# A change to a kernel

A Trainium2 kernel in raw Bass. Each change is traced through the code before it is run; then its result is given, and at the end why.

## The inputs

From the reference program:

~~~python
kernel_name = 'mk_early_fusion_embed_d1_tok_img2048_r4_a52673'
~~~

The reference program's inputs, by name, type and shape:

~~~text
x: float32 [16, 64, 64, 2]
x_txt: int32 [16, 128]
L0_tok_A: float32 [64, 64, 64, 2]
L0_tok_B: float32 [64, 64, 2]
L0_tok_log_dt: float32 [64, 1]
L0_txt_catid_time_matrix: float32 [168, 512]
L0_attn_W_in: float32 [2192, 512]
L0_attn_conv_w: float32 [1152, 4]
L0_attn_conv_b: float32 [1152]
L0_attn_dt_bias: float32 [16]
L0_attn_A_log: float32 [16]
L0_attn_D: float32 [16]
L0_attn_norm_w: float32 [1024]
L0_attn_W_out: float32 [512, 1024]
L0_ffn_gate_weight: float32 [32, 512]
L0_ffn_gate_up_proj: float32 [32, 384, 512]
L0_ffn_down_proj: float32 [32, 512, 192]
L0_ffn_similarity: float32 [32, 32]
~~~

## The kernel

This version passes the check below. Parts that the changes do not touch are left out, as marked.

~~~python
import concourse.bass as bass
from concourse import mybir
from contextlib import ExitStack
FP32 = mybir.dt.float32
BF16 = mybir.dt.bfloat16
I32 = mybir.dt.int32
U32 = mybir.dt.uint32
ALU = mybir.AluOpType
ACT = mybir.ActivationFunctionType
AX = mybir.AxisListType
P = 128
class Scope:
    def __init__(self, nc, ctx, tag):
        self.nc, self.ctx, self.tag = nc, ctx, tag
    def sb(self, name, shape, dt=FP32):
        return self.ctx.enter_context(self.nc.sbuf_tensor(f"{self.tag}_{name}", shape, dt))
    def bank(self, name, shape):
        return self.ctx.enter_context(self.nc.psum_tensor(f"{self.tag}_{name}", shape, FP32))
    def sem(self, name):
        return self.ctx.enter_context(self.nc.semaphore(f"{self.tag}_{name}"))
class Chain:
    def __init__(self, engine, sem):
        self.engine, self.sem, self.n = engine, sem, 0
    def mark(self, ins):
        ins.then_inc(self.sem, 1)
        self.n += 1
        return self.n
    def wait(self, n=None):
        self.engine.wait_ge(self.sem, self.n if n is None else n)
    def step(self, ins):
        self.mark(ins)
        self.wait()
    def restart(self):
        self.wait()
        self.engine.sem_clear(self.sem)
        self.n = 0
# ... lines 37 to 39 left out
TOK_H, TOK_N, TOK_C, TOK_L = 64, 64, 16, 512
GH = 4
GROUPS = 4
TOK_ITERS = TOK_H // (GH * GROUPS)
VCOLS = 128
UROWS = TOK_L // VCOLS
UCOLS = UROWS * TOK_C
R_SQ, R_F8, R_DA, R_POW, R_U0, R_U1, R_OUT = 0, 3, 4, 5, 12, 13, 14
# ... lines 48 to 53 stand in the diff
        pe.append(("mm", r))
        if r in TURNED:
# ... lines 56 to 71 left out
            act += [("p", r), ("z", r)]
        if r in (R_U0, R_U1):
# ... lines 74 to 80 stand in the diff
        u_raw = s.sb("u_raw", [P, NHEAD, P])
        v_raw = s.sb("v_raw", [P, NHEAD, P])
# ... lines 83 to 95 left out
        ident = s.sb("ident", [P, P])
# ... lines 97 to 99 left out
        consts = s.sem("consts")
# ... lines 101 to 117 left out
        slots = [(it, r, g) for it in range(TOK_ITERS) for r in range(ROUNDS) for g in range(GROUPS)]
# ... lines 119 to 122 left out
        with nc.Block() as block:
            @block.sync
            def _(sp):
                sp.dma_start(hdt[:], d_ldt).then_inc(params_in, 16)
                sp.dma_start(b_all[:], d_b).then_inc(params_in, 16)
                sp.dma_start(c_all[:], d_c).then_inc(params_in, 16)
                for it in range(TOK_ITERS):
                    for g in range(GROUPS):
                        h0, k0 = it * NHEAD + g * GH, g * GH
                        if it:
# ... lines 133 to 138 stand in the diff
                        sp.wait_ge(dve_done[g], dve_at(it, "o", R_OUT))
                        sp.dma_start(d_h1[:, h0:h0 + GH, :], oo[:, g]).then_inc(out_done[g], 16)
# ... lines 141 to 143 left out
            def _(pool):
                nc.gpsimd.memset(ident[:], 0.0).then_inc(consts, 1)
                nc.gpsimd.memset(sgn_c[:], 1.0).then_inc(consts, 1)
                pool.wait_ge(consts, 2)
                nc.gpsimd.affine_select(out=ident[:], in_=ident[:], compare_op=ALU.not_equal, fill=1.0,
                                        base=0, pattern=[[-1, P]], channel_multiplier=1).then_inc(consts, 1)
# ... lines 150 to 155 left out
                def scaled(it, g):
# ... lines 157 to 161 left out
                    for dst, src, hs in ((x, u_raw, hs_u), (xt, v_raw, hs_v)):
                        nc.gpsimd.tensor_tensor(
                            halves(dst[:, g]), halves(src[:, k0:k0 + GH, :]),
                            hs[:, h0:h0 + GH, :].unsqueeze(3).to_broadcast([P, GH, 2, TOK_N]), ALU.mult).then_inc(x_ready[g], 1)
                def sums(it, g):
                    pool.wait_ge(act_done[g], act_at(it, "z", R_U0))
                    if it:
# ... lines 169 to 180 stand in the diff
            def _(pe):
                mm, tr = nc.tensor.matmul, nc.tensor.transpose
                pe.wait_ge(consts, 4)
# ... lines 184 to 235 left out
            def _(dve):
# ... lines 237 to 239 left out
                top, low = slice(0, TOK_N), slice(TOK_N, P)
# ... lines 241 to 246 stand in the diff
                    f = w[:, g, :, P:2 * P]
                    if r == 0:
                        dve.wait_ge(pe_done[g], pe_at(it, "mm", r))
# ... lines 250 to 276 left out
                for n, (it, r, g) in enumerate(slots):
# ... lines 278 to 289 stand in the diff
                    if r == R_F8:
                        act.wait_ge(pe_done[g], pe_at(it, "mm", r))
                        nc.scalar.copy(pt[:, g], bank(g, 0, P)).then_inc(act_done[g], 1)
                    if R_POW <= r <= R_U0:
                        m = m_of(r)
                        act.wait_ge(pe_done[g], pe_at(it, "mm", r))
                        nc.scalar.copy(w[:, g, :, 0:P], bank(g, 0, P)).then_inc(act_done[g], 1)
                        n = m if r < R_U0 else 1
                        nc.scalar.copy(w[:, g, :, P + m:P + m + n], bank(g, P, P + n)).then_inc(act_done[g], 1)
                    if r == R_POW:
                        if it:
                            act.wait_ge(pe_done[g], pe_at(it - 1, "mm", R_OUT))
                        nc.scalar.activation(
                            uu[:, g, :, 0:TOK_C],
                            c_all[:, h0 * TOK_C:(h0 + GH) * TOK_C].rearrange("p (h c) -> p h c", c=TOK_C),
                            ACT.Copy, scale=sgn_c[:]).then_inc(act_done[g], 1)
                    if r == R_U0:
                        nc.scalar.copy(uu[:, g, :, TOK_C:2 * TOK_C], bank(g, P + 16, P + 16 + TOK_C)).then_inc(act_done[g], 1)
                    if r == R_U1:
                        act.wait_ge(pe_done[g], pe_at(it, "mm", r))
                        nc.scalar.copy(uu[:, g, :, 2 * TOK_C:4 * TOK_C], bank(g, 0, 2 * TOK_C)).then_inc(act_done[g], 1)
                def turned(it, r, g):
                    h0 = it * NHEAD + g * GH
                    act.wait_ge(pe_done[g], pe_at(it, "turn", r))
                    nc.scalar.copy(pt[:, g], bank(g, 0, P)).then_inc(act_done[g], 1)
                    if r == R_DA:
# ... lines 316 to 321 stand in the diff
KD = D // P
SLOTS = 168
SEQ_TOK, SEQ_TXT = 64, 128
SEQ = SEQ_TOK + SEQ_TXT
BATCH = 16
D_IN = 1024
MI = D_IN // P
NH, HP, NS = 16, 64, 64
TAPS = 4
PAD = TAPS - 1
COL_Z, COL_X, COL_B = 0, D_IN, 2 * D_IN
COL_DT, COL_C = COL_B + NS, COL_B + NS + NH
PROJ = COL_C + NS
TB, TC = MI, MI + 1
EPS = 1e-5
E, TOPK, PRIM = 32, 8, 4
SEC = TOPK - PRIM
TOKENS = BATCH * SEQ
ROWS = TOKENS + P
XW = D + E
EXP_TILES = TOKENS // P
SLOT_COLS = E * EXP_TILES + 1
# ... lines 344 to 462 stand in the diff
N_CONV = len(CONV_TILES)
BLK = SEQ_TOK
N_BLK = SEQ // BLK
S0 = P
S1 = SEQ - S0
# ... lines 468 to 471 left out
def ring_order():
    order = []
    for i in range(-1, PAIRS):
# ... lines 475 to 481 left out
        if i >= 0:
            order += [("o", i, j) for j in range(N_BLK)]
# ... lines 484 to 514 stand in the diff
        yb = s.sb("yb", [P, MI, N_BLK, 2, BLK])
# ... lines 516 to 522 stand in the diff
        m0 = s.sb("m0", [P, 2, NH, SEQ])
# ... lines 524 to 542 stand in the diff
        top = s.sb("top", [P, 3, TOPK])
# ... lines 544 to 556 left out
        posi = s.sb("posi", [P, 3, TOPK], I32)
# ... lines 558 to 569 stand in the diff
        ps_q = s.bank("ps_q", [P, D])
        g_main = ps_g[:, 0:2 * SEQ].rearrange("p (b t) -> p b t", b=2)
        g_tail = ps_g[:, 2 * SEQ:2 * SEQ + S1]
# ... lines 573 to 590 stand in the diff
        id_done = s.sem("id_done")
# ... lines 592 to 602 left out
        z_done = s.sem("z_done")
# ... lines 604 to 636 left out
        scat = s.sem("scat")
# ... lines 638 to 644 stand in the diff
            return place[kind, i, k] + 1
# ... lines 646 to 648 left out
            return 0 <= n < PAIRS
# ... lines 650 to 684 stand in the diff
                        if pairs(n + 1):
                            sp.wait_ge(tr_done, n + 1)
                            load_tokens(n + 1)
                        sp.wait_ge(td_in_done, n + 1)
                        sp.dma_start(a["cum"].rearrange("b h t -> h b t"), td_in[0:NH]).then_inc(cum_out, 16)
# ... lines 690 to 698 left out
                    if pairs(r):
                        sp.wait_ge(mk_done, r + 1)
                        store(x2, x2_out, "xg", r)
                    if pairs(i):
                        sp.wait_ge(res_done, i * 3 + 3)
                        store(hres[i % 2], h_out, "out", i)
                sp.wait_ge(h_out, PAIRS * 96)
# ... lines 706 to 742 stand in the diff
                    pool.indirect_dma_start(out=dst, out_offset=None, in_=a[table], in_offset=off,
                                            bounds_check=SLOTS - 1).then_inc(sem, 16)
                def norm_tokens(i):
                    pool.wait_ge(ve_done, i + 1)
                    nc.gpsimd.tensor_tensor(rstd1[:], ve1[:], mhalf[:, 0:1], ALU.pow).then_inc(rstd_done, 1)
                def project_text(i):
                    if i:
                        pool.wait_ge(ring_pe, made("z", i - 1, MI - 1))
# ... lines 751 to 775 left out
                def fill_lists(first, last):
                    for q in range(first, last):
                        j, k = q // TOPK, q % TOPK
                        pool.indirect_dma_start(
                            out=a["slots"], out_offset=bass.IndirectOffsetOnAxis(ap=slot[:, j, k:k + 1], axis=0),
                            in_=toki[:, j:j + 1], in_offset=None,
# ... lines 782 to 788 stand in the diff
                    if pairs(i):
# ... lines 790 to 806 left out
                    if pairs(i):
                        pool.wait_ge(ve2_done, i + 1)
                        nc.gpsimd.tensor_tensor(rstd[:], ve[:], mhalf[:], ALU.pow).then_inc(rstd2_done, 1)
                    if pairs(n + 1):
                        norm_tokens(n + 1)
# ... lines 812 to 814 left out
                fill_lists(8, 24)
# ... lines 816 to 823 stand in the diff
                    return bank(kind, i, k)[:, 0:2 * SEQ].rearrange("p (b t) -> p b t", b=2)
                def first_tap(i, kind, k, m):
                    src = halves(kind, i, k)
                    rows = P if m < MI else NS
                    if m == TB:
                        nc.scalar.copy(dtr[:], src[NS:NS + NH]).then_inc(dtr_done, 1)
                    nc.scalar.activation(xa[0:rows, m], src[0:rows], ACT.Identity, bias=cb[0:rows, m:m + 1],
                                         scale=cw[0:rows, m, TAPS - 1:TAPS]).then_inc(id_done, 1)
# ... lines 832 to 849 left out
                for i in range(-1, PAIRS + 1):
# ... lines 851 to 885 left out
                    if pairs(n):
# ... lines 887 to 889 left out
                        for c in range(2, N_CONV):
# ... lines 891 to 893 left out
                        decays(n, 1)
# ... lines 895 to 902 stand in the diff
                        was, j, q = uses[u]
                        if was == "bc":
                            pe.wait_ge(conv_done, j * N_CONV + q + 1)
                        elif was == "x":
                            pe.wait_ge(conv_done, j * N_CONV + 2 + q + 1)
                        elif was == "z":
                            pe.wait_ge(z_done, j * MI + q + 1)
# ... lines 910 to 926 left out
                def state_products(i, b, m2):
                    out = take_bank("y", i, b * 4 + m2)
                    for m in (2 * m2, 2 * m2 + 1):
                        c0 = (m % 2) * SEQ
                        for h in (2 * m, 2 * m + 1):
                            p0 = (h % 2) * HP
                            mm(out[p0:p0 + HP, c0:c0 + SEQ], xdt[:, b, h * HP:(h + 1) * HP], m0[:, b, h], start=True, stop=False)
                        for h in (2 * m, 2 * m + 1):
                            p0 = (h % 2) * HP
# ... lines 936 to 999 left out
                def x_transposes(i, k):
# ... lines 1001 to 1003 left out
                    for q in range(4):
                        m = half * 4 + q
                        src = xa[:, m, part, 0:S0] if part < 2 else xtail[:, m].rearrange("p b t -> p (b t)")
# ... lines 1007 to 1064 left out
                            x_transposes(n, k)
            @block.vector
# ... lines 1067 to 1076 stand in the diff
                    dve.wait_ge(tok_in, i * 16 + 16)
                    own.step(v.bn_stats(st1[:], hin[:]))
                    own.step(v.bn_aggr(mv1[:], st1[:]))
                    v.tensor_scalar(ve1[:], mv1[:, 1:2], EPS, None, ALU.add).then_inc(ve_done, 1)
                def norm_tokens(i):
                    dve.wait_ge(rstd_done, i + 1)
                    v.tensor_scalar(hin[:], hin[:], mv1[:, 0:1], rstd1[:], ALU.subtract, ALU.mult).then_inc(xn_done, 1)
# ... lines 1084 to 1099 left out
                def conv(i, c):
# ... lines 1101 to 1103 left out
                    src = bank(kind, i, k)[0:rows, 0:2 * SEQ].rearrange("p (b t) -> p b t", b=2)
# ... lines 1105 to 1206 left out
                def router_places(k):
# ... lines 1208 to 1220 left out
                    own.step(v.scalar_tensor_tensor(posk[:], hif[:], -float(P * SLOT_COLS - 1), posk[:], ALU.mult, ALU.add))
                    own.step(v.scalar_tensor_tensor(posk[:], topf[:], float(EXP_TILES), posk[:], ALU.mult, ALU.add))
                    if k:
                        dve.wait_ge(scat, k * (3 * TOPK * 16))
# ... lines 1225 to 1232 stand in the diff
                        steps_in(n)
# ... lines 1234 to 1283 left out
F_COL, F_W, F_RING, F_CW, F_ADD = range(5)
# ... lines 1285 to 1288 left out
def build_tile_table(nc, macc, tab, thr, iters, d_tab):
    with ExitStack() as ctx:
        s = Scope(nc, ctx, "tbl")
        ones_b = s.sb("ones_b", [P, P], BF16)
# ... lines 1293 to 1315 left out
        dve_own = s.sem("dve_own")
# ... lines 1317 to 1378 left out
def build_experts(nc, tab, thr, iters, a):
    with ExitStack() as ctx:
        s = Scope(nc, ctx, "moe")
        slots = s.sb("slots", [P, SLOT_COLS], I32)
        wgu = s.sb("wgu", [P, W_RING * KD, 2 * FF])
        wd = s.sb("wd", [FH, W_RING * 2, D])
        xg = [s.sb(f"xg{n}", [P, XW]) for n in range(2)]
# ... lines 1386 to 1393 left out
        ident = s.sb("ident", [P, P])
# ... lines 1395 to 1406 left out
        gate = s.sem("gate")
# ... lines 1408 to 1418 left out
        with nc.Block() as block:
# ... lines 1420 to 1526 left out
            def _(pe):
                mm, tr = nc.tensor.matmul, nc.tensor.transpose
# ... lines 1529 to 1561 left out
def build(nc, a):
    def scratch(name, shape, dt=FP32):
        a[name] = nc.dram_tensor(f"scratch_{name}", shape, dt, kind="Internal").ap()
    scratch("h1", (UROWS * TOK_C, TOK_H, VCOLS))
    scratch("ptab", (SLOTS, D))
    scratch("ztab", (SLOTS, PROJ))
    scratch("cum", (2, NH, SEQ))
# ... lines 1569 to 1579 stand in the diff
            build_experts(nc, tab, thr, iters, a)
def kernel(**inputs):
# ... lines 1582 to 1593 left out
    cw = np.zeros((P, N_CONV, TAPS), np.float32)
    cb = np.zeros((P, N_CONV), np.float32)
# ... lines 1596 to 1600 left out
    arrays = {
# ... lines 1602 to 1605 left out
        "tok_ldt": np.tile(x["L0_tok_log_dt"].reshape(1, TOK_H), (P, 1)),
# ... lines 1607 to 1630 left out
~~~

## The check

Each version is built for the chip and then run in the instruction-level simulator with its race detector on. The run must end, and the outputs must be finite and agree with the reference within bounds. A version can fail by a data race, a semaphore race, a deadlock, NaN or inf, wrong values, a read of memory that it has not written, or a refusal by the build. The simulator fills memory that was never written with NaN and refuses most reads of bytes that still belong to an earlier tile. The race detector takes semaphore waits and drains, with what follows from them, as order. Queue order serves between TensorE's matmuls and transposes, except in the row-tile case below; on another engine it does not order a compute instruction's write after an earlier compute instruction's read, whatever the distance. It also counts as data races, when nothing orders them, two engines on one PSUM bank and 32-partition quadrant, reads included; two matmuls from different row tiles of one tiling mode into one bank and quadrant; and two Pool instructions in which different Q7 cores both read or both write the same 16 partitions, the cores being counted from each operand's start partition. A wait on an engine's compute instruction covers its earlier compute instructions. Most reads of SBUF or PSUM bytes last written under another tensor's name are refused, padding included.

## Change 1, to the kernel above

~~~diff
--- before.py
+++ after.py
@@ -48,6 +48,7 @@
 ROUNDS = 15
 TURNED = [0, 1, 2, R_DA] + list(range(R_POW, R_U0))
 LAG = 2
+C_FILL = 3
 def tok_counts():
     pe, dve, act = [], [], []
     for r in range(ROUNDS):
@@ -74,7 +75,9 @@
             act.append(("u", r))
     act.append(("c", 0))
     return pe, dve, act
-def build_tokens(nc, d_u, d_v, d_b, d_c, d_ldt, d_h1):
+def build_tokens(nc, win, macc, head, tab, a):
+    d_u, d_v, d_b, d_c, d_ldt, d_h1 = a["tok_u"], a["tok_v"], a["tok_b"], a["tok_c"], a["tok_ldt"], a["h1"]
+    parts = row_chunks(SLOTS, P)
     with ExitStack() as ctx:
         s = Scope(nc, ctx, "tok")
         NHEAD = GROUPS * GH
@@ -133,6 +136,26 @@
                             sp.wait_ge(x_ready[g], it * 2)
                         sp.dma_start(u_raw[:, k0:k0 + GH, :], d_u[:, h0:h0 + GH, :]).then_inc(raw_in[g], 16)
                         sp.dma_start(v_raw[:, k0:k0 + GH, :], d_v[:, h0:h0 + GH, :]).then_inc(raw_in[g], 16)
+                        if it == 0 and g == 0:
+                            for n, (r0, k) in enumerate(parts):
+                                sp.dma_start(tab.cat[0:k, n], a["cat"][r0:r0 + k, :]).then_inc(tab.cat_in, 16)
+                    if it == 0:
+                        sp.dma_start(win[:], a["win"].rearrange("(k p) n -> p k n", p=P)).then_inc(tab.win_in, 16)
+                        for dst, src in ((head.wout[:], a["wout"].rearrange("(m p) n -> p m n", p=P)),
+                                         (head.nw[:], a["nw"]), (head.gate[:], a["gate"].rearrange("(k p) n -> p k n", p=P)),
+                                         (head.cw[:], a["cw"]), (head.cb[:], a["cb"]), (head.dcol[:], a["dcol"]),
+                                         (head.dtb[:], a["dtb"]), (head.ea[:], a["alog"]), (head.txt[:], a["txt"])):
+                            sp.dma_start(dst, src).then_inc(head.par_in, 16)
+                    if it == 1:
+                        sp.wait_ge(head.c_own, C_FILL)
+                        for j in range(SEC):
+                            sp.dma_start(head.sim4[j * E:(j + 1) * E, j * E:(j + 1) * E], a["sim"]).then_inc(head.par_in, 16)
+                        sp.dma_start(a["slots"].rearrange("(p c) o -> p (c o)", p=P), tab.dummy[:]).then_inc(head.filled, 16)
+                        sp.dma_start(a["xg"][TOKENS:ROWS, :], tab.zero[:]).then_inc(head.filled, 16)
+                        sp.dma_start(a["out"][TOKENS:ROWS, :], tab.zero[:, 0:D]).then_inc(head.filled, 16)
+                        for n, (r0, k) in enumerate(parts):
+                            sp.wait_ge(tab.probs_done, n + 1)
+                            sp.dma_start(a["ptab"][r0:r0 + k, :], tab.ex[0:k, n]).then_inc(tab.stored, 16)
                 for it in range(TOK_ITERS):
                     for g in range(GROUPS):
                         h0 = it * NHEAD + g * GH
@@ -169,12 +192,50 @@
                         pool.wait_ge(pe_done[g], pe_at(it - 1, "mm", R_OUT))
                     nc.gpsimd.tensor_tensor(vv[:, g], w[:, g, :, P:P + VCOLS], w[:, g, :, P + 1:P + 1 + VCOLS],
                                             ALU.add).then_inc(v_ready[g], 1)
+                def head_constants():
+                    c = Chain(pool, head.c_own)
+                    c.step(nc.gpsimd.memset(head.sim4[:], 0.0))
+                    c.step(nc.gpsimd.memset(tab.zero[:], 0.0))
+                    c.step(nc.gpsimd.iota(tab.dummy[:], pattern=[[0, SLOT_COLS]], base=TOKENS, channel_multiplier=1))
+                    assert c.n == C_FILL
+                    c.step(nc.gpsimd.memset(head.ident[:], 0.0))
+                    c.step(nc.gpsimd.affine_select(out=head.ident[:], in_=head.ident[:], compare_op=ALU.not_equal, fill=1.0,
+                                                   base=0, pattern=[[-1, P]], channel_multiplier=1))
+                    c.step(nc.gpsimd.memset(head.mask[:], 1.0))
+                    c.step(nc.gpsimd.affine_select(out=head.mask[:], in_=head.mask[:], compare_op=ALU.is_ge, fill=0.0,
+                                                   base=0, pattern=[[1, SEQ]], channel_multiplier=-1))
+                    c.step(nc.gpsimd.memset(head.lower[:], 1.0))
+                    c.step(nc.gpsimd.affine_select(out=head.lower[:], in_=head.lower[:], compare_op=ALU.is_gt, fill=0.0,
+                                                   base=0, pattern=[[1, P]], channel_multiplier=-1))
+                    c.step(nc.gpsimd.memset(head.ones_b[:], 1.0))
+                    c.step(nc.gpsimd.memset(head.mhalf[:], -0.5))
+                    c.step(nc.gpsimd.memset(head.ones[:], 1.0))
+                    c.step(nc.gpsimd.memset(macc[:], 0.0))
+                    c.step(nc.gpsimd.iota(head.iota_e[:], pattern=[[1, E]], base=0, channel_multiplier=0,
+                                          allow_small_or_imprecise_dtypes=True))
+                    c.step(nc.gpsimd.tensor_copy(head.mask_t[0:S1], head.mask[0:S1, 0:S1]))
+                    c.step(nc.gpsimd.tensor_copy(head.mask_t[S1:P], head.mask[S1:P, S1:2 * S1]))
+                    c.step(nc.gpsimd.iota(head.tokf[0:BLK], pattern=[[BLK, N_BLK]], base=0, channel_multiplier=1,
+                                          allow_small_or_imprecise_dtypes=True))
+                    c.step(nc.gpsimd.iota(head.tokf[BLK:P], pattern=[[BLK, N_BLK]], base=SEQ, channel_multiplier=1,
+                                          allow_small_or_imprecise_dtypes=True))
+                    for n, (r0, k) in enumerate(parts):
+                        pool.wait_ge(tab.ve_done, n + 1)
+                        nc.gpsimd.tensor_tensor(tab.rstd[0:k, n:n + 1], tab.ve[0:k, n:n + 1], head.mhalf[0:k, n:n + 1],
+                                                ALU.pow).then_inc(tab.rstd_done, 1)
+                    pool.wait_ge(head.par_in, (N_PAR + SEC) * 16)
+                    c.step(nc.gpsimd.affine_select(out=head.sim4[:], in_=head.sim4[:], compare_op=ALU.not_equal, fill=1.0,
+                                                   base=0, pattern=[[-1, P]], channel_multiplier=1))
+                    for m in range(MI):
+                        c.step(nc.gpsimd.tensor_tensor(head.wout[:, m], head.wout[:, m], head.nw[:, m:m + 1].to_broadcast([P, D]), ALU.mult))
                 for g in range(GROUPS):
                     scaled(0, g)
                 for it in range(TOK_ITERS):
                     if it + 1 < TOK_ITERS:
                         for g in range(GROUPS):
                             scaled(it + 1, g)
+                    if it == 0:
+                        head_constants()
                     for g in range(GROUPS):
                         sums(it, g)
             @block.tensor
@@ -241,6 +302,18 @@
                 for rows, hs, k, sign in ((top, hs_u, 0, 1.0), (top, hs_u, 1, -1.0), (low, hs_u, 0, 1.0), (low, hs_u, 1, 1.0),
                                           (top, hs_v, 0, 1.0), (top, hs_v, 1, 1.0), (low, hs_v, 0, -1.0), (low, hs_v, 1, 1.0)):
                     v.tensor_scalar(hs[rows, :, k], hdt[rows], sign, None, ALU.mult).then_inc(hs_done, 1)
+                own = Chain(dve, tab.dve_own)
+                dve.wait_ge(tab.cat_in, 32)
+                for n, (r0, k) in enumerate(parts):
+                    v.tensor_reduce(tab.nmx[0:k, n:n + 1], tab.cat[0:k, n], AX.X, ALU.max, negate=True).then_inc(tab.nmx_done, 1)
+                for n, (r0, k) in enumerate(parts):
+                    dve.wait_ge(tab.ex_done, n + 1)
+                    own.step(v.reciprocal(tab.rs[0:k, n:n + 1], tab.sm[0:k, n:n + 1]))
+                    v.tensor_scalar(tab.ex[0:k, n], tab.ex[0:k, n], tab.rs[0:k, n:n + 1], None, ALU.mult).then_inc(tab.probs_done, 1)
+                    dve.wait_ge(tab.probs_done, n + 1)
+                    own.step(v.bn_stats(tab.st[0:k, n], tab.ex[0:k, n]))
+                    own.step(v.bn_aggr(tab.mv[0:k, n], tab.st[0:k, n]))
+                    v.tensor_scalar(tab.ve[0:k, n:n + 1], tab.mv[0:k, n, 1:2], EPS, None, ALU.add).then_inc(tab.ve_done, 1)
                 dve.wait_ge(consts, 4)
                 eye = ident[:].unsqueeze(1).to_broadcast([P, GH, P])
                 def step(it, r, g):
@@ -278,12 +351,21 @@
                     step(it, r, g)
                     if n >= LAG and R_POW <= slots[n - LAG][1] < R_U0:
                         turned(*slots[n - LAG])
+                    if (it, r) == (1, 0) and g < len(parts):
+                        k = parts[g][1]
+                        dve.wait_ge(tab.rstd_done, g + 1)
+                        v.tensor_scalar(tab.xn[0:k, g], tab.ex[0:k, g], tab.mv[0:k, g, 0:1], tab.rstd[0:k, g:g + 1],
+                                        ALU.subtract, ALU.mult).then_inc(tab.xn_done, 1)
             @block.scalar
             def _(act):
                 act.wait_ge(params_in, 48)
                 nc.scalar.activation(hdt[:], hdt[:], ACT.Exp).then_inc(hdt_done, 1)
                 act.wait_ge(hdt_done, 1)
                 nc.scalar.mul(hdt[:], hdt[:], 0.5).then_inc(hdt_done, 1)
+                for n, (r0, k) in enumerate(parts):
+                    act.wait_ge(tab.nmx_done, n + 1)
+                    nc.scalar.activation(tab.ex[0:k, n], tab.cat[0:k, n], ACT.Exp, bias=tab.nmx[0:k, n:n + 1],
+                                         accum_out=tab.sm[0:k, n:n + 1]).then_inc(tab.ex_done, 1)
                 act.wait_ge(consts, 4)
                 def step(it, r, g):
                     h0 = it * NHEAD + g * GH
@@ -316,6 +398,9 @@
                         nc.scalar.copy(w[:, g, :, P:P + 1], b_all[:, h0:h0 + GH].unsqueeze(2)).then_inc(act_done[g], 1)
                 for n, (it, r, g) in enumerate(slots):
                     step(it, r, g)
+                    if (it, r, g) == (1, 0, 0):
+                        act.wait_ge(head.par_in, (N_PAR + SEC) * 16)
+                        nc.scalar.activation(head.ea[:], head.ea[:], ACT.Exp).then_inc(head.w_own, 1)
                     if n >= LAG and slots[n - LAG][1] in (0, 1, 2, R_DA):
                         turned(*slots[n - LAG])
 D = 512
@@ -344,119 +429,151 @@
 PAIRS = BATCH // 2
 def row_chunks(n, size):
     return [(a, min(size, n - a)) for a in range(0, n, size)]
-def build_table(nc, win, d_win, d_cat, d_ptab, d_ztab):
+class Head:
+    def __init__(self, nc, ctx):
+        s = Scope(nc, ctx, "head")
+        self.wout = s.sb("wout", [P, MI, D])
+        self.nw = s.sb("nw", [P, MI])
+        self.gate = s.sb("gate", [P, KD, E])
+        self.sim4 = s.sb("sim4", [P, P])
+        self.cw = s.sb("cw", [P, N_CONV, TAPS])
+        self.cb = s.sb("cb", [P, N_CONV])
+        self.dcol = s.sb("dcol", [P, MI])
+        self.dtb = s.sb("dtb", [NH, 1])
+        self.ea = s.sb("ea", [NH, 1])
+        self.txt = s.sb("txt", [P, BATCH], I32)
+        self.ident = s.sb("ident", [P, P])
+        self.lower = s.sb("lower", [P, P], BF16)
+        self.ones_b = s.sb("ones_b", [P, P], BF16)
+        self.ones = s.sb("ones", [P, SEQ])
+        self.mask = s.sb("mask", [P, SEQ])
+        self.mask_t = s.sb("mask_t", [P, S1])
+        self.mhalf = s.sb("mhalf", [P, N_BLK])
+        self.iota_e = s.sb("iota_e", [P, E])
+        self.tokf = s.sb("tokf", [P, 3])
+        self.hin = s.sb("hin", [P, D])
+        self.st1 = s.sb("st1", [P, 6])
+        self.mv1 = s.sb("mv1", [P, 2])
+        self.ve1 = s.sb("ve1", [P, 1])
+        self.rstd1 = s.sb("rstd1", [P, 1])
+        self.par_in = s.sem("par_in")
+        self.w_own = s.sem("w_own")
+        self.c_own = s.sem("c_own")
+        self.filled = s.sem("filled")
+        self.tok_in = s.sem("tok_in")
+        self.ve_done = s.sem("ve_done")
+        self.rstd_done = s.sem("rstd_done")
+        self.xn_done = s.sem("xn_done")
+N_PAR = 9
+class Table:
+    def __init__(self, nc, ctx):
+        s = Scope(nc, ctx, "tab")
+        self.cat = s.sb("cat", [P, 2, D])
+        self.ex = s.sb("ex", [P, 2, D])
+        self.xn = s.sb("xn", [P, 2, D])
+        self.nmx = s.sb("nmx", [P, 2])
+        self.sm = s.sb("sm", [P, 2])
+        self.rs = s.sb("rs", [P, 2])
+        self.st = s.sb("st", [P, 2, 6])
+        self.mv = s.sb("mv", [P, 2, 2])
+        self.ve = s.sb("ve", [P, 2])
+        self.rstd = s.sb("rstd", [P, 2])
+        self.zero = s.sb("zero", [P, XW])
+        self.dummy = s.sb("dummy", [P, SLOT_COLS], I32)
+        self.cat_in = s.sem("cat_in")
+        self.win_in = s.sem("win_in")
+        self.nmx_done = s.sem("nmx_done")
+        self.ex_done = s.sem("ex_done")
+        self.ve_done = s.sem("ve_done")
+        self.rstd_done = s.sem("rstd_done")
+        self.xn_done = s.sem("xn_done")
+        self.probs_done = s.sem("probs_done")
+        self.stored = s.sem("stored")
+        self.dve_own = s.sem("dve_own")
+def token_rows(a, i):
+    return bass.AP(a["h1"].tensor, i * (2 * TOK_H * VCOLS), [[VCOLS, P], [TOK_C * TOK_H * VCOLS, UROWS], [1, VCOLS]])
+def build_table(nc, win, head, tab, a):
     parts = row_chunks(SLOTS, P)
     chunks = row_chunks(PROJ, D)
+    rest = parts[1][1]
     with ExitStack() as ctx:
-        s = Scope(nc, ctx, "tab")
-        cat = s.sb("cat", [P, 2, D])
-        ex = s.sb("ex", [P, 2, D])
-        xn = s.sb("xn", [P, 2, D])
+        s = Scope(nc, ctx, "ztab")
         xnt = s.sb("xnt", [P, KD, SLOTS])
-        zt = s.sb("zt", [P, 2, PROJ])
-        nmx = s.sb("nmx", [P, 2])
-        sm = s.sb("sm", [P, 2])
-        rs = s.sb("rs", [P, 2])
-        st = s.sb("st", [P, 2, 6])
-        mv = s.sb("mv", [P, 2, 2])
-        ve = s.sb("ve", [P, 2])
-        rstd = s.sb("rstd", [P, 2])
-        mhalf = s.sb("mhalf", [P, 2])
-        ident = s.sb("ident", [P, P])
+        zt = s.sb("zt", [P, PROJ])
+        zr = s.sb("zr", [P, (len(chunks) + 1) // 2, D])
         ps_t = s.bank("ps_t", [P, KD, P])
         ps_t2 = s.bank("ps_t2", [P, KD, P])
         ps_z = [s.bank(f"ps_z{n}", [P, D]) for n in range(4)]
-        cat_in = s.sem("cat_in")
-        win_in = s.sem("win_in")
-        consts = s.sem("consts")
-        nmx_done = s.sem("nmx_done")
-        ex_done = s.sem("ex_done")
-        ve_done = s.sem("ve_done")
-        rstd_done = s.sem("rstd_done")
-        xn_done = s.sem("xn_done")
-        probs_done = s.sem("probs_done")
         t_done = s.sem("t_done")
         xnt_done = s.sem("xnt_done")
         z_done = s.sem("z_done")
         z_read = s.sem("z_read")
-        stored = s.sem("stored")
-        dve_own = s.sem("dve_own")
+        dve_own = s.sem("own")
         with nc.Block() as block:
             @block.sync
             def _(sp):
-                for n, (a, k) in enumerate(parts):
-                    sp.dma_start(cat[0:k, n], d_cat[a:a + k, :]).then_inc(cat_in, 16)
-                sp.dma_start(win[:], d_win.rearrange("(k p) n -> p k n", p=P)).then_inc(win_in, 16)
-                for n, (a, k) in enumerate(parts):
-                    sp.wait_ge(probs_done, n + 1)
-                    sp.dma_start(d_ptab[a:a + k, :], ex[0:k, n]).then_inc(stored, 16)
-                for n, (a, k) in enumerate(parts):
-                    sp.wait_ge(z_read, (n + 1) * len(chunks))
-                    sp.dma_start(d_ztab[a:a + k, :], zt[0:k, n]).then_inc(stored, 16)
-                sp.wait_ge(stored, 64)
+                sp.dma_start(head.hin[:].rearrange("p (i j) -> p i j", j=VCOLS), token_rows(a, 0)).then_inc(head.tok_in, 16)
+                sp.wait_ge(z_read, len(chunks))
+                sp.dma_start(a["ztab"][0:P, :], zt[:]).then_inc(tab.stored, 16)
+                for u, (c, w) in enumerate(chunks):
+                    p0 = u % 2 * HP
+                    sp.wait_ge(z_read, len(chunks) + u + 1)
+                    sp.dma_start(a["ztab"][P:SLOTS, c:c + w], zr[p0:p0 + rest, u // 2, 0:w]).then_inc(tab.stored, 16)
+                sp.wait_ge(tab.stored, 16 * (2 + 1 + len(chunks)))
+                sp.wait_ge(head.filled, 48)
             @block.gpsimd
             def _(pool):
-                nc.gpsimd.memset(ident[:], 0.0).then_inc(consts, 1)
-                nc.gpsimd.memset(mhalf[:], -0.5).then_inc(consts, 1)
-                pool.wait_ge(consts, 2)
-                nc.gpsimd.affine_select(out=ident[:], in_=ident[:], compare_op=ALU.not_equal, fill=1.0,
-                                        base=0, pattern=[[-1, P]], channel_multiplier=1).then_inc(consts, 1)
-                for n, (a, k) in enumerate(parts):
-                    pool.wait_ge(ve_done, n + 1)
-                    nc.gpsimd.tensor_tensor(rstd[0:k, n:n + 1], ve[0:k, n:n + 1], mhalf[0:k, n:n + 1],
-                                            ALU.pow).then_inc(rstd_done, 1)
+                pool.wait_ge(head.ve_done, 1)
+                nc.gpsimd.tensor_tensor(head.rstd1[:], head.ve1[:], head.mhalf[:, 0:1], ALU.pow).then_inc(head.rstd_done, 1)
             @block.scalar
             def _(act):
-                for n, (a, k) in enumerate(parts):
-                    act.wait_ge(nmx_done, n + 1)
-                    nc.scalar.activation(ex[0:k, n], cat[0:k, n], ACT.Exp, bias=nmx[0:k, n:n + 1],
-                                         accum_out=sm[0:k, n:n + 1]).then_inc(ex_done, 1)
-                for n, (a, k) in enumerate(parts):
+                for n, (r0, k) in enumerate(parts):
                     act.wait_ge(t_done, n + 1)
-                    nc.scalar.copy(xnt[:, :, a:a + k], (ps_t, ps_t2)[n][:, :, 0:k]).then_inc(xnt_done, 1)
+                    nc.scalar.copy(xnt[:, :, r0:r0 + k], (ps_t, ps_t2)[n][:, :, 0:k]).then_inc(xnt_done, 1)
             @block.vector
             def _(dve):
+                v = nc.vector
                 own = Chain(dve, dve_own)
-                for n, (a, k) in enumerate(parts):
-                    dve.wait_ge(cat_in, 32)
-                    nc.vector.tensor_reduce(nmx[0:k, n:n + 1], cat[0:k, n], AX.X, ALU.max, negate=True).then_inc(nmx_done, 1)
-                for n, (a, k) in enumerate(parts):
-                    dve.wait_ge(ex_done, n + 1)
-                    own.step(nc.vector.reciprocal(rs[0:k, n:n + 1], sm[0:k, n:n + 1]))
-                    nc.vector.tensor_scalar(ex[0:k, n], ex[0:k, n], rs[0:k, n:n + 1], None, ALU.mult).then_inc(probs_done, 1)
-                    dve.wait_ge(probs_done, n + 1)
-                    own.step(nc.vector.bn_stats(st[0:k, n], ex[0:k, n]))
-                    own.step(nc.vector.bn_aggr(mv[0:k, n], st[0:k, n]))
-                    nc.vector.tensor_scalar(ve[0:k, n:n + 1], mv[0:k, n, 1:2], EPS, None, ALU.add).then_inc(ve_done, 1)
-                    dve.wait_ge(rstd_done, n + 1)
-                    nc.vector.tensor_scalar(xn[0:k, n], ex[0:k, n], mv[0:k, n, 0:1], rstd[0:k, n:n + 1],
-                                            ALU.subtract, ALU.mult).then_inc(xn_done, 1)
-                u = 0
-                for n, (a, k) in enumerate(parts):
-                    for c, w in chunks:
-                        u += 1
-                        dve.wait_ge(z_done, u)
-                        nc.vector.tensor_copy(zt[0:k, n, c:c + w], ps_z[(u - 1) % 4][0:k, 0:w]).then_inc(z_read, 1)
+                dve.wait_ge(head.tok_in, 16)
+                own.step(v.bn_stats(head.st1[:], head.hin[:]))
+                own.step(v.bn_aggr(head.mv1[:], head.st1[:]))
+                v.tensor_scalar(head.ve1[:], head.mv1[:, 1:2], EPS, None, ALU.add).then_inc(head.ve_done, 1)
+                dve.wait_ge(head.rstd_done, 1)
+                v.tensor_scalar(head.hin[:], head.hin[:], head.mv1[:, 0:1], head.rstd1[:], ALU.subtract, ALU.mult).then_inc(head.xn_done, 1)
+                for u, (c, w) in enumerate(chunks):
+                    dve.wait_ge(z_done, u + 1)
+                    v.tensor_copy(zt[:, c:c + w], ps_z[u % 4][:, 0:w]).then_inc(z_read, 1)
+                for u, (c, w) in enumerate(chunks):
+                    p0 = u % 2 * HP
+                    dve.wait_ge(z_done, len(chunks) + u + 1)
+                    v.tensor_copy(zr[p0:p0 + rest, u // 2, 0:w], ps_z[(len(chunks) + u // 2) % 4][p0:p0 + rest, 0:w]).then_inc(z_read, 1)
             @block.tensor
             def _(pe):
-                pe.wait_ge(consts, 3)
-                for n, (a, k) in enumerate(parts):
-                    pe.wait_ge(xn_done, n + 1)
+                mm = nc.tensor.matmul
+                for n, (r0, k) in enumerate(parts):
                     for t in range(KD):
-                        last = nc.tensor.transpose((ps_t, ps_t2)[n][:, t, 0:k], xn[0:k, n, t * P:(t + 1) * P], ident[0:k, 0:k])
+                        last = nc.tensor.transpose((ps_t, ps_t2)[n][:, t, 0:k], tab.xn[0:k, n, t * P:(t + 1) * P], head.ident[0:k, 0:k])
                     last.then_inc(t_done, 1)
-                pe.wait_ge(win_in, 16)
-                u = 0
-                for n, (a, k) in enumerate(parts):
-                    pe.wait_ge(xnt_done, n + 1)
-                    for c, w in chunks:
-                        if u >= 4:
-                            pe.wait_ge(z_read, u - 3)
-                        for t in range(KD):
-                            last = nc.tensor.matmul(ps_z[u % 4][0:k, 0:w], xnt[:, t, a:a + k], win[:, t, c:c + w],
-                                                    start=t == 0, stop=t == KD - 1)
-                        last.then_inc(z_done, 1)
-                        u += 1
+                pe.wait_ge(tab.win_in, 16)
+                pe.wait_ge(xnt_done, 1)
+                for u, (c, w) in enumerate(chunks):
+                    if u >= 4:
+                        pe.wait_ge(z_read, u - 3)
+                    for t in range(KD):
+                        last = mm(ps_z[u % 4][:, 0:w], xnt[:, t, 0:P], win[:, t, c:c + w], start=t == 0, stop=t == KD - 1)
+                    last.then_inc(z_done, 1)
+                pe.wait_ge(xnt_done, 2)
+                n_z = len(chunks)
+                for u in range(0, n_z, 2):
+                    both = [(q, *chunks[q]) for q in range(u, min(u + 2, n_z))]
+                    pe.wait_ge(z_read, n_z + u // 2 - 3 if n_z + u // 2 - 4 < n_z else n_z + (n_z + u // 2 - 4 - n_z) * 2 + 2)
+                    for t in range(KD):
+                        for q, c, w in both:
+                            p0 = q % 2 * HP
+                            last = mm(ps_z[(n_z + u // 2) % 4][p0:p0 + rest, 0:w], xnt[:, t, P:SLOTS], win[:, t, c:c + w],
+                                      start=t == 0, stop=t == KD - 1)
+                            if t == KD - 1:
+                                last.then_inc(z_done, 1)
 RING = 5
 BC_TILES = [(COL_B, NS + NH, MI), (COL_C, NS, MI + 1)]
 CONV_TILES = [TB, TC] + list(range(MI))
@@ -484,31 +601,21 @@
         if n < PAIRS:
             order += [("xt", n, k) for k in range(N_XT)]
     return order
-def build_layer(nc, win, macc, a):
+def build_layer(nc, win, macc, head, a):
     with ExitStack() as ctx:
         s = Scope(nc, ctx, "lay")
-        wout = s.sb("wout", [P, MI, D])
-        nw = s.sb("nw", [P, MI])
-        gate = s.sb("gate", [P, KD, E])
-        sim4 = s.sb("sim4", [P, P])
-        cw = s.sb("cw", [P, N_CONV, TAPS])
-        cb = s.sb("cb", [P, N_CONV])
-        dcol = s.sb("dcol", [P, MI])
-        dtb = s.sb("dtb", [NH, 1])
-        ea = s.sb("ea", [NH, 1])
-        txt = s.sb("txt", [P, BATCH], I32)
-        hin = s.sb("hin", [P, D])
-        mv1 = s.sb("mv1", [P, 2])
-        ve1 = s.sb("ve1", [P, 1])
-        rstd1 = s.sb("rstd1", [P, 1])
+        wout, gate, sim4, txt = head.wout, head.gate, head.sim4, head.txt
+        cw, cb, dcol, dtb, ea = head.cw, head.cb, head.dcol, head.dtb, head.ea
+        hin, st1, mv1, ve1, rstd1 = head.hin, head.st1, head.mv1, head.ve1, head.rstd1
+        ident, lower, ones_b, ones = head.ident, head.lower, head.ones_b, head.ones
+        mask, mask_t, mhalf, iota_e, tokf = head.mask, head.mask_t, head.mhalf, head.iota_e, head.tokf
+        tok_in, ve_done, rstd_done, xn_done = head.tok_in, head.ve_done, head.rstd_done, head.xn_done
         hres = [s.sb(f"hres{n}", [P, N_BLK, D]) for n in range(2)]
         zt = s.sb("zt", [P, 2, PROJ])
-        st1 = s.sb("st1", [P, 6])
         st = s.sb("st", [P, 6])
         mv = s.sb("mv", [P, N_BLK, 2])
         ve = s.sb("ve", [P, N_BLK])
         rstd = s.sb("rstd", [P, N_BLK])
-        mhalf = s.sb("mhalf", [P, N_BLK])
         xnt = s.sb("xnt", [P, KD, P])
         zs = s.sb("zs", [P, MI, 2, SEQ])
         xa = s.sb("xa", [P, N_CONV, 2, SEQ])
@@ -516,7 +623,6 @@
         sq = s.sb("sq", [P, MI, N_BLK * 2 * BLK])
         dtr = s.sb("dtr", [NH, 2, SEQ])
         dtn = s.sb("dtn", [NH, 2, SEQ])
-        ones = s.sb("ones", [P, SEQ])
         td_in = s.sb("td_in", [48, 2, SEQ])
         td_tail = s.sb("td_tail", [48, 2, S1])
         td = s.sb("td", [P, 3, 48])
@@ -524,19 +630,13 @@
         m1 = s.sb("m1", [P, NH, S1])
         gm = s.sb("gm", [P, 2, SEQ])
         gt = s.sb("gt", [P, S1])
-        mask = s.sb("mask", [P, SEQ])
-        mask_t = s.sb("mask_t", [P, S1])
         xdt = s.sb("xdt", [P, 3, D_IN])
-        ident = s.sb("ident", [P, P])
-        lower = s.sb("lower", [P, P], BF16)
-        ones_b = s.sb("ones_b", [P, P], BF16)
         ssv = s.sb("ssv", [P, N_BLK])
         rr = s.sb("rr", [P, N_BLK])
         x2 = s.sb("x2", [P, N_BLK, XW])
         x2t = s.sb("x2t", [P, 2, KD, P])
         oht = s.sb("oht", [P, N_BLK, P])
         prod = s.sb("prod", [P, N_BLK * TOPK * E])
-        iota_e = s.sb("iota_e", [P, E])
         lg = s.sb("lg", [P, 3, E])
         mx = s.sb("mx", [P, 3])
         sm = s.sb("sm", [P, 3])
@@ -558,12 +658,9 @@
         hif = s.sb("hif", [P, 3, TOPK])
         slotf = s.sb("slotf", [P, 3, TOPK])
         slot = s.sb("slot", [P, 3, TOPK], I32)
-        tokf = s.sb("tokf", [P, 3])
         toki = s.sb("toki", [P, 3], I32)
         xtail = x2t[:].rearrange("p j k t -> p (j k t)").rearrange("p (m b t) -> p m b t", m=MI, b=2)
         simr = oht[:].rearrange("p j (k e) -> p j k e", e=E)
-        dummy = m0[:].rearrange("p b h t -> p (b h t)")[:, 0:SLOT_COLS].bitcast(I32)
-        zero = zt[:, 0, 0:XW]
         ring = [s.bank(f"ring{n}", [P, D]) for n in range(RING)]
         ps_tr = s.bank("ps_tr", [P, KD, P])
         ps_g = s.bank("ps_g", [P, D])
@@ -573,18 +670,10 @@
         ss_cols = ps_g[:, 2 * SEQ + S1:2 * SEQ + S1 + N_BLK]
         q_sim = ps_q[:, 0:3 * P].rearrange("p (j e) -> p j e", j=3)
         q_lg = ps_q[:, 3 * P:3 * P + 3 * E].rearrange("p (j e) -> p j e", j=3)
-        par_in = s.sem("par_in")
-        c_own = s.sem("c_own")
         consts = s.sem("consts")
-        filled = s.sem("filled")
-        w_done = s.sem("w_done")
-        tok_in = s.sem("tok_in")
         res_in = [s.sem(f"res_in{n}") for n in range(2)]
         gat_z = s.sem("gat_z")
         gat_p = [s.sem(f"gat_p{n}") for n in range(2)]
-        ve_done = s.sem("ve_done")
-        rstd_done = s.sem("rstd_done")
-        xn_done = s.sem("xn_done")
         tr_done = s.sem("tr_done")
         xnt_done = s.sem("xnt_done")
         ring_pe = s.sem("ring_pe")
@@ -638,7 +727,6 @@
         dve_own = s.sem("dve_own")
         pool_own = s.sem("pool_own")
         act_own = s.sem("act_own")
-        N_PAR = 13
         uses = ring_order()
         place = {use: u for u, use in enumerate(uses)}
         def made(kind, i, k):
@@ -650,35 +738,19 @@
         with nc.Block() as block:
             @block.sync
             def _(sp):
-                for dst, src in ((wout[:], a["wout"].rearrange("(m p) n -> p m n", p=P)),
-                                 (nw[:], a["nw"]), (gate[:], a["gate"].rearrange("(k p) n -> p k n", p=P)),
-                                 (cw[:], a["cw"]), (cb[:], a["cb"]), (dcol[:], a["dcol"]),
-                                 (dtb[:], a["dtb"]), (ea[:], a["alog"]), (txt[:], a["txt"])):
-                    sp.dma_start(dst, src).then_inc(par_in, 16)
-                sp.wait_ge(c_own, 11)
-                for j in range(SEC):
-                    sp.dma_start(sim4[j * E:(j + 1) * E, j * E:(j + 1) * E], a["sim"]).then_inc(par_in, 16)
-                def token_rows(i):
-                    return bass.AP(a["h1"].tensor, i * (2 * TOK_H * VCOLS),
-                                   [[VCOLS, P], [TOK_C * TOK_H * VCOLS, UROWS], [1, VCOLS]])
                 def load_tokens(i):
-                    sp.dma_start(hin[:].rearrange("p (i j) -> p i j", j=VCOLS), token_rows(i)).then_inc(tok_in, 16)
+                    sp.dma_start(hin[:].rearrange("p (i j) -> p i j", j=VCOLS), token_rows(a, i)).then_inc(tok_in, 16)
                 def load_residual(i):
                     if i >= 2:
                         sp.wait_ge(h_out, (i - 1) * 96)
                         sp.wait_ge(x2_done, (i - 1) * 3)
-                    sp.dma_start(hres[i % 2][:, 0].rearrange("p (i j) -> p i j", j=VCOLS), token_rows(i)).then_inc(res_in[i % 2], 16)
+                    sp.dma_start(hres[i % 2][:, 0].rearrange("p (i j) -> p i j", j=VCOLS), token_rows(a, i)).then_inc(res_in[i % 2], 16)
                 def store(rows, sem, dst, i):
                     for j in range(N_BLK):
                         for b in range(2):
                             r0 = i * (2 * SEQ) + b * SEQ + j * BLK
                             sp.dma_start(a[dst][r0:r0 + BLK, :], rows[b * BLK:(b + 1) * BLK, j]).then_inc(sem, 16)
-                load_tokens(0)
                 load_residual(0)
-                sp.dma_start(a["slots"].rearrange("(p c) o -> p (c o)", p=P), dummy).then_inc(filled, 16)
-                sp.dma_start(a["xg"][TOKENS:ROWS, :], zero).then_inc(filled, 16)
-                sp.dma_start(a["out"][TOKENS:ROWS, :], zero[:, 0:D]).then_inc(filled, 16)
-                sp.wait_ge(filled, 48)
                 for i in range(-1, PAIRS + 1):
                     n, r = i + 1, i - 1
                     if pairs(n):
@@ -706,37 +778,8 @@
                 sp.wait_ge(x2_out, PAIRS * 96)
             @block.gpsimd
             def _(pool):
-                c = Chain(pool, c_own)
-                c.step(nc.gpsimd.memset(ident[:], 0.0))
-                c.step(nc.gpsimd.affine_select(out=ident[:], in_=ident[:], compare_op=ALU.not_equal, fill=1.0,
-                                               base=0, pattern=[[-1, P]], channel_multiplier=1))
-                c.step(nc.gpsimd.memset(mask[:], 1.0))
-                c.step(nc.gpsimd.affine_select(out=mask[:], in_=mask[:], compare_op=ALU.is_ge, fill=0.0,
-                                               base=0, pattern=[[1, SEQ]], channel_multiplier=-1))
-                c.step(nc.gpsimd.memset(lower[:], 1.0))
-                c.step(nc.gpsimd.affine_select(out=lower[:], in_=lower[:], compare_op=ALU.is_gt, fill=0.0,
-                                               base=0, pattern=[[1, P]], channel_multiplier=-1))
-                c.step(nc.gpsimd.memset(ones_b[:], 1.0))
-                c.step(nc.gpsimd.memset(zero, 0.0))
-                c.step(nc.gpsimd.memset(mhalf[:], -0.5))
-                c.step(nc.gpsimd.memset(sim4[:], 0.0))
-                c.step(nc.gpsimd.iota(dummy, pattern=[[0, SLOT_COLS]], base=TOKENS, channel_multiplier=1))
+                c = Chain(pool, consts)
                 c.step(nc.gpsimd.memset(td_in[:], 0.0))
-                c.step(nc.gpsimd.memset(ones[:], 1.0))
-                c.step(nc.gpsimd.memset(macc[:], 0.0))
-                c.step(nc.gpsimd.iota(iota_e[:], pattern=[[1, E]], base=0, channel_multiplier=0,
-                                      allow_small_or_imprecise_dtypes=True))
-                c.step(nc.gpsimd.tensor_copy(mask_t[0:S1], mask[0:S1, 0:S1]))
-                c.step(nc.gpsimd.tensor_copy(mask_t[S1:P], mask[S1:P, S1:2 * S1]))
-                c.step(nc.gpsimd.iota(tokf[0:BLK], pattern=[[BLK, N_BLK]], base=0, channel_multiplier=1,
-                                      allow_small_or_imprecise_dtypes=True))
-                c.step(nc.gpsimd.iota(tokf[BLK:P], pattern=[[BLK, N_BLK]], base=SEQ, channel_multiplier=1,
-                                      allow_small_or_imprecise_dtypes=True))
-                pool.wait_ge(par_in, N_PAR * 16)
-                nc.gpsimd.affine_select(out=sim4[:], in_=sim4[:], compare_op=ALU.not_equal, fill=1.0,
-                                        base=0, pattern=[[-1, P]], channel_multiplier=1).then_inc(consts, 1)
-                pool.wait_ge(consts, 1)
-                pool.wait_ge(filled, 48)
                 own = Chain(pool, pool_own)
                 def gather_rows(dst, table, i, h, sem):
                     off = bass.IndirectOffsetOnAxis(ap=txt[:, i * 2 + h:i * 2 + h + 1], axis=0)
@@ -782,7 +825,6 @@
                             bounds_check=P * SLOT_COLS - 1, oob_is_err=False).then_inc(scat, 16)
                 project_text(0)
                 text_rows(0)
-                norm_tokens(0)
                 for i in range(-1, PAIRS + 1):
                     n, r = i + 1, i - 1
                     late = pairs(i - 2)
@@ -816,8 +858,6 @@
                 pool.wait_ge(scat, PAIRS * 3 * TOPK * 16)
             @block.scalar
             def _(act):
-                act.wait_ge(par_in, N_PAR * 16)
-                nc.scalar.activation(ea[:], ea[:], ACT.Exp).then_inc(w_done, 1)
                 own = Chain(act, act_own)
                 def halves(kind, i, k):
                     act.wait_ge(ring_pe, made(kind, i, k))
@@ -895,8 +935,6 @@
             @block.tensor
             def _(pe):
                 mm, tr = nc.tensor.matmul, nc.tensor.transpose
-                pe.wait_ge(consts, 1)
-                pe.wait_ge(w_done, 2)
                 def take_bank(kind, i, k):
                     u = place[kind, i, k] - RING
                     if u >= 0:
@@ -1067,10 +1105,7 @@
             def _(dve):
                 v = nc.vector
                 own = Chain(dve, dve_own)
-                dve.wait_ge(par_in, N_PAR * 16)
                 dve.wait_ge(consts, 1)
-                v.tensor_tensor(wout[:], wout[:], nw[:].unsqueeze(2).to_broadcast([P, MI, D]), ALU.mult).then_inc(w_done, 1)
-                dve.wait_ge(w_done, 2)
                 pk = prod[:].rearrange("p (j k e) -> p (j k) e", k=TOPK, e=E)
                 ohk = oh[:].rearrange("p j k e -> p (j k) e")
                 def new_tokens(i):
@@ -1225,8 +1260,6 @@
                     own.mark(v.tensor_copy(toki[:], tokf[:]))
                     v.tensor_scalar(on[:], on[:], -1.0e6, 1.0e6, ALU.mult, ALU.add).then_inc(slot_done, 1)
                     own.step(v.tensor_scalar(tokf[:], tokf[:], float(2 * SEQ), None, ALU.add))
-                new_tokens(0)
-                norm_tokens(0)
                 for i in range(-1, PAIRS + 1):
                     n, r = i + 1, i - 1
                     if pairs(n):
@@ -1569,11 +1602,15 @@
     scratch("xg", (ROWS, XW))
     scratch("slots", (P * SLOT_COLS, 1), I32)
     scratch("tab", (FIELDS, ENTRIES), I32)
-    build_tokens(nc, a["tok_u"], a["tok_v"], a["tok_b"], a["tok_c"], a["tok_ldt"], a["h1"])
     with nc.sbuf_tensor("macc", [P, E], BF16) as macc:
         with nc.sbuf_tensor("win_sb", [P, KD, PROJ], FP32) as win:
-            build_table(nc, win, a["win"], a["cat"], a["ptab"], a["ztab"])
-            build_layer(nc, win, macc, a)
+            with ExitStack() as ctx:
+                head = Head(nc, ctx)
+                with ExitStack() as tab_ctx:
+                    tab = Table(nc, tab_ctx)
+                    build_tokens(nc, win, macc, head, tab, a)
+                    build_table(nc, win, head, tab, a)
+                build_layer(nc, win, macc, head, a)
         with (nc.sbuf_tensor("tile_tab", [1, FIELDS, ENTRIES], I32) as tab, nc.sbuf_tensor("room", [1, E], I32) as thr,
               nc.sbuf_tensor("iters", [1, 1], I32) as iters):
             build_tile_table(nc, macc, tab, thr, iters, a["tab"])
~~~

### Trace

1. Hunks in order.
 - `C_FILL = 3`; `build_tokens` takes win, macc, head, tab, a.
 - SP in tokens also loads cat, win and nine parameters. At it 1 it loads four sim blocks and issues three fills and two ptab stores.
 - Pool gains `head_constants()` at it 0.
 - DVE gains table softmax statistics up front and xn at (1, 0, g).
 - ACT gains table Exp up front and exp of `head.ea` at (1,0,0).
 - New classes Head and Table; `token_rows` becomes global.
 - `build_table` keeps the transposes and products, packs the 40-row part into half-banks with `zr`, and normalises pair 0 of `hin`.
 - `build_layer` aliases head tensors and drops their setup, waits and first token load.
 - `build` nests head and tab scopes.

2. Sizes. `row_chunks(168,128)` gives (0,128) and (128,40), so rest = 40. PROJ = 2048+64+16+64 = 2192, so there are five chunks: 512 four times, then 144. TOK_ITERS is 4. N_PAR = 9, SEC = 4, so `(N_PAR + SEC) * 16` = 208. The parameter tuple has wout, nw, gate, cw, cb, dcol, dtb, ea, txt: nine; with four sim DMAs, 13 * 16 = 208. The count agrees, and 208 is the final total, so no subset of DMAs can meet it.

3. Can the tokens block deadlock? SP at it 0 needs nothing for its new loads. At it 1 SP waits `x_ready[g]` >= 2, met by `scaled(0,g)`, and issues raw loads before `sp.wait_ge(head.c_own, C_FILL)`. Pool runs scaled(0), then scaled(1), whose raws are already issued, then head_constants. Step 3 of the chain is the dummy iota, before any wait on SP, so SP passes.
 Pool then waits `tab.ve_done`. DVE makes it in its preamble from `cat_in` 32 and ACT's `ex_done`; ACT needs `nmx_done`, which DVE issues for both parts before it waits. Pool's wait for 208 needs only SP past c_own 3. `sums(0,g)` comes last, as scaled(1) already preceded it. The waits within scaled are left out; their place before sums is unchanged. DVE at (1,0) waits `rstd_done`, issued by Pool before the 208 wait. ACT at (1,0,0) waits 208. None of those producers needs iteration 1 work. No cycle.

4. Table data hazards in tokens. `cat_in` 32 is the total of two DMAs. Exp n reads nmx column n after `nmx_done` n+1. DVE takes `ex_done` n+1, reciprocal by `own.step`, scales ex in place, and waits `probs_done` before bn_stats. The ptab store only reads ex after probs_done, and xn later also reads it. mv is stepped; rstd is waited on. `g < len(parts)` covers g = 0 and 1, both columns. Each pair is ordered by a wait.

5. Pool hazards. Each constant goes through `c.step`, which waits for itself. The half-partition operations, `mask_t[S1:P]` and `tokf[BLK:P]`, give different core-to-partition maps, so an unwaited neighbour would matter; both are stepped. The rstd pair is unwaited, but both start at partition 0 and write disjoint columns. mhalf is [P,3], memset before. sim4 is memset at step 1, DMA'd after c_own 3 and selected after 208. The wout multiply in place is chained, after par_in covers both wout and nw; no PSUM operand is involved.

6. Fills. slots reads `tab.dummy`, xg and out read `tab.zero`, all after c_own 3. Are sources kept alive? `sp.wait_ge(head.filled, 48)` sits in build_table, inside tab_ctx. `stored`: 2 ptab + 1 + 5 = 8, and `16 * (2 + 1 + len(chunks))` = 128. Both are closed there.

7. build_table PE. The transposes read tab.xn and head.ident, written in the previous block; its end separates the scopes, on which the reuse of bytes by successive kernels already rests. win_in is waited. First-part banks are 0,1,2,3,0, with chunk 4 waiting `z_read` 1, that is, bank 0 copied. The remainder uses bank (5+u//2)%4: u=0 bank 1, u=2 bank 2, u=4 bank 3. The wait is n_z+u//2-3 as 5+u//2-4 = 1,2,3 are below 5: values 2, 3, 4. These cover chunks 1, 2, 3, exactly the previous users.

8. Do the two interleaved groups in one bank clear each other's bits? The outputs are rows 0:40 and 64:104, quadrants 0-1 and 2-3. The Trainium skill's PSUM page makes a first matmul's zero region the bank times the quadrants written, and calls groups in different quadrants independent. Each also begins with `start=t == 0`. K is 128 throughout, so no second row tile arises. The 40-column output at 64 stays on a legal column start.

9. DVE reads rows 0:40 after z_done 5+u+1 while PE may still write rows 64:104 of that bank. The same page says different quadrants of one bank do not collide. z_done increments come as q, then q+1, matching u. The last u=4 is alone at p0=0, width 144. zr [P,3,512] receives u//2 = 0,0,1,1,2; the stores read just the rows and width copied, after z_read 5+u+1. zt goes out at z_read 5, fully written.

10. Pair 0 of hin. SP loads it from h1; the closing out_done waits of tokens lie in left-out lines, and the old layer's load relied on the same end of tokens. DVE steps statistics, Pool makes rstd1, DVE normalises and raises xn_done to 1. In the layer, i=-1 has SP wait tr_done 1 before load_tokens(1), tok_in reaches 32, ve_done 2, and Pool's `norm_tokens(n + 1)` begins at 1. Counts carry over because the semaphores live in Head. Removed pool and DVE calls for pair 0 match.

11. Removed layer waits. par_in, w_done and filled covered ident, wout, ea, sim4 and the fills, all finished in earlier blocks. What remains is td_in: memset by Pool into consts 1, waited by Pool and DVE. PE dropped its consts wait. Its visible consumer, the cum store, goes through td_in_done. The td_in writers are left out; DVE is covered by `dve.wait_ge(consts, 1)`. Pool also issues its first text gather only after that step, and anything downstream of the gather follows the memset. The old `dummy` and `zero` views covered only parts of m0 and zt, so no whole-tensor initialisation was lost.

12. Space and names. Head adds about 23 KiB and tab about 18 KiB to tokens beside win's 35,072 bytes; the tokens total cannot be formed, though the printed tensors leave room. The layer holds the same tensors as before, now split with head. build_table uses six banks. N_PAR, EPS and SEC are module names resolved at call time; `r0` replaces the loop name `a`.

13. Weighing. No printed line leaves an open fault. The riskiest new access is the packed half-bank product with its early DVE copy; disjoint quadrants and the `z_read` 2, 3, 4 waits close it. The residual doubt is left-out tokens code, the td_in writers and tokens space. The forecast is a pass.

Verdict before the run: it passes the check (chance of passing: 82 in 100).

### Result

The version passed the check.

## Why change 1 passed

A near version deadlocked:

~~~text
DeadlockException: Deadlock detected!
simulate(): machine quiescent with 45 timeline(s) still parked — deadlock:
  core 0 I-100: parked on SemWait { wait: SyncWait { sync_type: semaphore, id: 126, ant_name: Some("tok_x_ready0"), wait_mode: sem_ge_imm, wait_value: Some(6), wait_reg: None }, receive_overhead_ns: 0 }
  core 0 I-248: parked on SemWait { wait: SyncWait { sync_type: semaphore, id: 100, ant_name: Some("head_par_in"), wait_mode: sem_ge_imm, wait_value: Some(208), wait_reg: None }, receive_overhead_ns: 8 }
[cut]
~~~

From that version to this one:

~~~diff
--- before.py
+++ after.py
@@ -147,13 +147,14 @@
                                          (head.dtb[:], a["dtb"]), (head.ea[:], a["alog"]), (head.txt[:], a["txt"])):
                             sp.dma_start(dst, src).then_inc(head.par_in, 16)
-                sp.wait_ge(head.c_own, C_FILL)
-                for j in range(SEC):
-                    sp.dma_start(head.sim4[j * E:(j + 1) * E, j * E:(j + 1) * E], a["sim"]).then_inc(head.par_in, 16)
-                sp.dma_start(a["slots"].rearrange("(p c) o -> p (c o)", p=P), tab.dummy[:]).then_inc(head.filled, 16)
-                sp.dma_start(a["xg"][TOKENS:ROWS, :], tab.zero[:]).then_inc(head.filled, 16)
-                sp.dma_start(a["out"][TOKENS:ROWS, :], tab.zero[:, 0:D]).then_inc(head.filled, 16)
-                for n, (r0, k) in enumerate(parts):
-                    sp.wait_ge(tab.probs_done, n + 1)
-                    sp.dma_start(a["ptab"][r0:r0 + k, :], tab.ex[0:k, n]).then_inc(tab.stored, 16)
+                    if it == 1:
+                        sp.wait_ge(head.c_own, C_FILL)
+                        for j in range(SEC):
+                            sp.dma_start(head.sim4[j * E:(j + 1) * E, j * E:(j + 1) * E], a["sim"]).then_inc(head.par_in, 16)
+                        sp.dma_start(a["slots"].rearrange("(p c) o -> p (c o)", p=P), tab.dummy[:]).then_inc(head.filled, 16)
+                        sp.dma_start(a["xg"][TOKENS:ROWS, :], tab.zero[:]).then_inc(head.filled, 16)
+                        sp.dma_start(a["out"][TOKENS:ROWS, :], tab.zero[:, 0:D]).then_inc(head.filled, 16)
+                        for n, (r0, k) in enumerate(parts):
+                            sp.wait_ge(tab.probs_done, n + 1)
+                            sp.dma_start(a["ptab"][r0:r0 + k, :], tab.ex[0:k, n]).then_inc(tab.stored, 16)
                 for it in range(TOK_ITERS):
                     for g in range(GROUPS):
~~~

The easiest place to break is SP's queue order against Pool's. In `head_constants`, Pool stops at `pool.wait_ge(head.par_in, (N_PAR + SEC) * 16)`, which is 13 × 16 = 208. The last four of those DMAs are the `a["sim"]` loads on SP. Pool calls `head_constants()` after `scaled(0, g)` and `scaled(1, g)`, and reaches `scaled(2, g)` only later.

In this version the sim loads stand under `if it == 1:`, before SP's raw loads of iterations 2 and 3. SP needs only `x_ready[g]` at 2, from `scaled(0, g)`, and then `c_own` at 3. Pool reaches that count before its wait for 208, once the iteration 1 raw loads that SP has already issued land. So 208 is reached.

The near version put the same lines after the whole loop. At iteration 3, `sp.wait_ge(x_ready[g], it * 2)` asks for 6, which needs `scaled(2, g)`. That comes after Pool's wait for 208, and 208 needs sim loads that SP has not issued. The message shows both waits: `tok_x_ready0` at 6 (I-100, likely SP) and `head_par_in` at 208 (I-248, Pool or ACT, since both wait for that value; the list is cut). The deciding rule is that each queue issues in program order; in the printed code these waits form a cycle.

The trace in hindsight. The forecast was right. Step 3 decided it: it places the sim loads after SP's iteration 1 waits and finds Pool's `c_own` 3 reachable before the wait for 208. It does not spell out the waits of iterations 2 and 3, but the loads precede both. Step 13 ranks the half-bank product as riskiest, while the near run broke on the placement treated in step 3. Recounted: 208, 128, z_read 2, 3, 4 and 35,072 all agree. No step upsets the forecast, but two sentences are loose. In step 3, "None of those producers needs iteration 1 work" overlooks that Pool reaches `head_constants()` only after `scaled(1, g)`, and SP the sim loads only after the iteration 1 raw loads. In step 12, the printed shapes give 22,800 bytes for Head and 17,644 for the table, which is about 22.3 and 17.2 KiB. Steps 3, 10 and 11 lean on left-out lines (`scaled`, the `out_done` waits, the `td_in` writers), and step 12's "leave room" is a guess. The pass settles those doubts for the simulator only; a chip run is not run.

To carry over. When DMAs that another engine waits for are added to an in-order issuing queue, list the waits ahead of them on that queue and check that none needs work the waiting engine does only afterwards.
